# A change to a kernel

A Trainium2 kernel in Tile. Each change is traced through the code before it is run; then its result is given, and at the end why.

## The inputs

The reference program's inputs, by name, type and shape:

~~~text
x: float32 [4, 8, 512, 512]
L0_conv_Wq: float32 [512, 512]
L0_conv_bnq_g: float32 [512]
L0_conv_bnq_b: float32 [512]
L0_conv_bnq_m: float32 [512]
L0_conv_bnq_v: float32 [512]
L0_conv_Wk: float32 [512, 512]
L0_conv_bnk_g: float32 [512]
L0_conv_bnk_b: float32 [512]
L0_conv_bnk_m: float32 [512]
L0_conv_bnk_v: float32 [512]
L0_conv_Wv: float32 [512, 512]
L0_conv_bnv_g: float32 [512]
L0_conv_bnv_b: float32 [512]
L0_conv_bnv_m: float32 [512]
L0_conv_bnv_v: float32 [512]
L0_conv_Wp: float32 [512, 512]
L0_conv_bnp_g: float32 [512]
L0_conv_bnp_b: float32 [512]
L0_conv_bnp_m: float32 [512]
L0_conv_bnp_v: float32 [512]
L0_conv_bias_table: float32 [1023, 8]
L0_conv_gate_scale: float32 [512]
L0_conv_gate_shift: float32 [512]
L1_conv_w: float32 [8, 1, 13, 13]
L2_conv_weight: float32 [8, 8, 3, 3]
L2_conv_bias: float32 [8]
L3_conv_weight: float32 [8, 8, 3, 3]
L3_conv_bias: float32 [8]
~~~

## The kernel

This version passes the check below.

~~~python
import math
from contextlib import ExitStack
import numpy as np
import concourse.bass as bass
import concourse.tile as tile
from concourse import bass_isa, mybir
from concourse._compat import with_exitstack
from concourse.masks import make_identity
F32 = mybir.dt.float32
BF16 = mybir.dt.bfloat16
F16 = mybir.dt.float16
F32R = mybir.dt.float32r
AF = mybir.ActivationFunctionType
ALU = mybir.AluOpType
AX = mybir.AxisListType
PSUM = bass.MemoryType.PSUM
P = 128
T, B, N, D, H = 4, 8, 512, 512, 8
DH = D // H
NC = N // P
G = 4
PAIR = B // G
EPS = 1e-5
MAX_Q = 127.0
ROUND = 12582912.0
K1, R1 = 13, 6
PH, NV = 4, D // 4
W1_IN, W1_OUT = 28, 16
W1_N = N // W1_OUT
X1_R, X1_U = N + 2 * R1, (D + 2 * R1) // PH
SHIFTS = 4
K1_P, M1 = W1_IN * PH, W1_OUT * PH
N_PS1 = 4
W2_ROWS = 16
W_IN, W_STEP, W_ALL = 8, 6, 85
N_PAIRS = (W_ALL + 3) // 4
W2_N = 2 * N_PAIRS - 1
HALF = P // 2
RING = 24
def place(q):
    p, c = divmod(q, 4)
    return p, c // 2, (c % 2) ^ (c // 2)
def windows(k):
    p, j = divmod(k, 2)
    every = [(a, 4 * p + 2 * j + (a ^ j)) for a in range(2)]
    return [(a, q) for a, q in every if q < W_ALL]
def valid(q):
    return 0 if q == 0 else 1, W_IN if q == W_ALL - 1 else W_IN - 1
BN = [f"L0_conv_bn{n}_{s}" for n in "qkvp" for s in "gbmv"]
COLS = BN + ["L0_conv_gate_scale", "L0_conv_gate_shift"]
def shape_constants():
    p = np.arange(P)
    block = (p[:, None] // DH == p[None, :] // DH).astype(np.float32)
    mask2 = np.zeros((2, W_IN, B, W2_N, 2), np.float32)
    for k in range(W2_N):
        for a, q in windows(k):
            mask2[a, slice(*valid(q)), :, k] = 1
    group = p % B // PAIR
    ind = (group[:, None] == np.arange(G)).astype(np.float32)
    same = (group[:, None] == group[None, :]).astype(np.float32)
    slide = np.zeros((K1, PH, W1_IN + W1_OUT - 1, PH), np.float32)
    for d in range(K1):
        slide[d, np.arange(PH), W1_OUT - 1 + d, np.arange(PH)] = 1
    eye = np.zeros((P // PH, PH, SHIFTS, W1_OUT, PH), np.float32)
    for o in range(W1_OUT):
        for f in range(PH):
            eye[o + R1, (f + R1) % PH, (f + R1) // PH, o, f] = 1
    c128 = np.concatenate(
        [block, same, ind, mask2.reshape(P, -1), eye.reshape(P, -1)], 1
    )
    c24 = np.zeros((3, B, 2 * W_IN + 1, B), np.float32)
    for dy in range(3):
        c24[dy, np.arange(B), W_IN - 1 + dy, np.arange(B)] = 1
    return c128, slide.reshape(K1, -1), c24.reshape(3 * B, -1)
@with_exitstack
def network(ctx: ExitStack, tc: tile.TileContext, i: dict, out: bass.AP):
    nc = tc.nc
    x_in = i["x"]
    x1d = [[tc.dram_tile([X1_R, PH * X1_U], F32, name=f"x1_{t}_{b}") for b in range(B)] for t in range(T)]
    x2d = [tc.dram_tile([N * B, D], F32, name=f"x2_{t}") for t in range(T)]
    const = ctx.enter_context(tc.tile_pool(name="const", bufs=1))
    small = ctx.enter_context(tc.tile_pool(name="small", bufs=2))
    n_c = i["c128"].shape[1] - SHIFTS * M1
    c128 = const.tile([P, n_c], F32, name="c128")
    nc.gpsimd.dma_start(c128, i["c128"][:, :n_c])
    at = 0
    def part(n):
        nonlocal at
        at += n
        return c128[:, at - n : at]
    block, same, ind = part(P), part(P), part(G)
    mask2 = part(W2_N * 2)
    ident = const.tile([P, P], F32, name="ident")
    make_identity(nc, ident)
    n_half = PAIR * N * 2
    avg = const.tile([P, P], F32, name="avg")
    nc.vector.memset(avg, 1.0 / n_half)
    avg_quarter = const.tile([P, P], F32, name="avg_quarter")
    nc.vector.memset(avg_quarter, 0.5 / n_half)
    avg_same = const.tile([P, P], F32, name="avg_same")
    nc.vector.tensor_scalar_mul(avg_same, same, 1.0 / n_half)
    neg_half = const.tile([P, 4 * G], F32, name="neg_half")
    nc.vector.memset(neg_half, -0.5)
    def group_stats(stats, n_groups, n, mask, weights, psum, name, n_each=D // 2, bufs=2):
        mean, m2 = stats[:, :, :, 1], stats[:, :, :, 2]
        gs = [P, n_groups]
        buf = small.tile([P, n_groups, n], F32, tag="gbuf", name=f"gbuf_{name}")
        part_sum = small.tile(gs, F32, tag="gsum", name=f"gsum_{name}")
        m = small.tile(gs, F32, tag=f"gmean_{bufs}", name=f"gmean_{name}", bufs=bufs)
        r = small.tile(gs, F32, tag=f"grstd_{bufs}", name=f"grstd_{name}", bufs=bufs)
        masks = mask.unsqueeze(1).to_broadcast([P, n_groups, n]) if mask is not None else None
        def over_partitions(src):
            nc.vector.tensor_reduce(part_sum, src, AX.X, ALU.add)
            ps = psum.tile(gs, F32, tag="misc", name=f"gps_{name}")
            nc.tensor.matmul(ps, lhsT=weights, rhs=part_sum, start=True, stop=True)
            return ps
        if mask is None:
            nc.vector.tensor_copy(m, over_partitions(mean))
        else:
            nc.vector.tensor_mul(buf, mean, masks)
            nc.vector.tensor_copy(m, over_partitions(buf))
        nc.vector.tensor_sub(buf, mean, m.unsqueeze(2).to_broadcast([P, n_groups, n]))
        nc.vector.tensor_mul(buf, buf, buf)
        nc.vector.scalar_tensor_tensor(
            buf, m2, 1.0 / n_each, buf, op0=ALU.mult, op1=ALU.add
        )
        if mask is not None:
            nc.vector.tensor_mul(buf, buf, masks)
        nc.vector.tensor_scalar_add(r, over_partitions(buf), EPS)
        nc.gpsimd.tensor_tensor(r, r, neg_half[:, :n_groups], op=ALU.pow)
        return m, r
    r1 = const.tile([P, G, T], F32, name="r1")
    mr1 = const.tile([P, G, T], F32, name="mr1")
    st1 = [const.tile([P, T, PAIR, NC, 2, 6], F32, name=f"st1_{g}") for g in range(G)]
    band1d = tc.dram_tile([K1_P, B * SHIFTS * M1], F32, name="band1d")
    def norm1(g, psum):
        m, r = group_stats(
            st1[g].rearrange("p t b c k (h z) -> p t (b c k h) z", z=3), T, PAIR * NC * 4, None,
            avg_quarter, psum, f"x1_{g}", n_each=D // 4,
        )
        nc.vector.tensor_copy(r1[:, g, :], r)
        nc.vector.tensor_mul(mr1[:, g, :], m, r)
    with ExitStack() as s:
        layer0(s, tc, i, x_in, x1d, ident, block, avg, group_stats, st1, norm1, band1d)
    def pool(name, bufs=1, **where):
        return tc.tile_pool(name=name, bufs=bufs, reuse_waits="tile", **where)
    late = ctx.enter_context(pool("late", side="right"))
    st2 = late.tile([P, T, B, W1_N // 2 // N_PS1, 6], F32, name="st2")
    m2 = late.tile([P, T, G], F32, name="m2")
    r2 = late.tile([P, T, G], F32, name="r2")
    most = late.tile([P, G], F32, name="most")
    early = {
        "x": ctx.enter_context(pool("x2", 6, side="right")),
        "u": ctx.enter_context(pool("u2", 4, side="right")),
        "y": ctx.enter_context(pool("y2", 2, side="right")),
        "o": ctx.enter_context(pool("o3", 6, side="right")),
    }
    with ExitStack() as s:
        ps_1 = s.enter_context(pool("ps_2", space=PSUM))
        layer1 = Layer1(s, tc, i, x1d, x2d, avg, group_stats, r1, mr1, st2, m2, r2, most, band1d, ps_1, pool)
        layer1.group(0)
        for g in range(1, G):
            if g == 1:
                norm1(G - 1, ps_1)
                w23 = weights23(tc, i, late, early["y"], ps_1, ident)
            layer1.group(g)
        layer1.next_norm(G - 1)
    with ExitStack() as s:
        layers23(
            s, tc, x2d, out, ident, ind, mask2, avg_same, group_stats, m2, r2, most, w23, early, pool
        )
def layer0(s, tc, i, x_in, x1d, ident, block, avg, group_stats, st1, norm1, band1d):
    nc = tc.nc
    half_scale = 0.5 / math.sqrt(D)
    ps_mm = s.enter_context(tc.tile_pool(name="ps_mm", bufs=2, space=PSUM))
    ps_b = s.enter_context(tc.tile_pool(name="ps_b", bufs=2, space=PSUM))
    ps_1 = s.enter_context(tc.tile_pool(name="ps_1", bufs=1, space=PSUM))
    wpool = s.enter_context(tc.tile_pool(name="w0", bufs=1))
    wT = {n: wpool.tile([P, NC, D], F32, name=f"w_{n}") for n in "vkq"}
    c_twice = {n: wpool.tile([P, D], F32, name=f"c2_{n}") for n in "vkp"}
    toep = [wpool.tile([P, H, NC * P + N - P], BF16, name=f"toep_{j}") for j in range(3)]
    wpT = [wpool.tile([P, NC, D], F32R, name=f"wp_{j}") for j in range(2)]
    cols = wpool.tile([P, len(COLS), NC], F32, name="cols")
    a_half = wpool.tile([P, 4, NC], F32, name="a_half")
    c_half = wpool.tile([P, 4, NC], F32, name="c_half")
    xp = s.enter_context(tc.tile_pool(name="x0", bufs=10))
    small0 = s.enter_context(tc.tile_pool(name="s0", bufs=4))
    x1p = s.enter_context(tc.tile_pool(name="x1p", bufs=2))
    state = s.enter_context(tc.tile_pool(name="state", bufs=1))
    work = s.enter_context(tc.tile_pool(name="work", bufs=1))
    def load_weights(n):
        nc.scalar.dma_start(wT[n], i[f"wT_{n}"].rearrange("(c p) e -> p c e", p=P))
    nc.scalar.dma_start(cols.rearrange("p a b -> p (a b)"), i["cols"])
    bn = cols[:, :16, :].rearrange("p (n s) c -> p n s c", s=4)
    ones = wpool.tile([P, P], F32, name="ones")
    nc.vector.memset(ones, 1.0)
    def batch_norms():
        neg_half = wpool.tile([P, 4, NC], F32, name="nh0")
        nc.vector.memset(neg_half, -0.5)
        nc.vector.tensor_scalar_add(a_half, bn[:, :, 3, :], EPS)
        nc.gpsimd.tensor_tensor(a_half, a_half, neg_half, op=ALU.pow)
        nc.vector.tensor_mul(a_half, a_half, bn[:, :, 0, :])
        nc.vector.tensor_scalar_mul(a_half, a_half, 0.5)
        c = c_half[:, :3, :]
        nc.vector.scalar_tensor_tensor(
            c, bn[:, :3, 2, :], -1.0, a_half[:, :3, :], op0=ALU.mult, op1=ALU.mult
        )
        nc.vector.scalar_tensor_tensor(
            c, bn[:, :3, 1, :], 0.5, c, op0=ALU.mult, op1=ALU.add
        )
    def along_free(cols):
        ps = ps_mm.tile([P, D], F32, tag="mm", name="ps_free")
        for c in range(NC):
            diag = work.tile([P, P], F32, tag="diag", name="diag", bufs=2)
            nc.vector.tensor_scalar_mul(diag, ident, cols[:, c : c + 1])
            nc.tensor.matmul(
                ps[:, c * P : (c + 1) * P], lhsT=ones, rhs=diag, start=True, stop=True
            )
        return ps
    def phases(x):
        return x.rearrange("p (v g) -> p g v", g=PH)
    def prepare_in(n):
        j = "qkvp".index(n)
        scale = along_free(a_half[:, j, :])
        for k in range(NC):
            nc.vector.tensor_mul(wT[n][:, k, :], wT[n][:, k, :], scale)
        return nc.scalar.mul(c_twice[n], along_free(c_half[:, j, :]), 2.0).ins
    def prepare_bias():
        n_u = toep[0].shape[2]
        table = i["table"]
        hankel = state.tile([P, 2, n_u], F32, tag="h_o", name="hankel")
        rest = state.tile([P, 2, n_u], F32, tag="h_p", name="rest")
        for h in range(H):
            src, r = hankel[:, h % 2, :], rest[:, h % 2, :]
            nc.scalar.dma_start(
                src, bass.AP(table.tensor, h * (2 * N - 1), [[1, P], [1, n_u]])
            )
            dst = [w[:, h, :] for w in toep]
            nc.scalar.copy(dst[0], src[:, ::-1])
            nc.vector.tensor_sub(r, src[:, ::-1], dst[0])
            nc.scalar.copy(dst[1], r)
            nc.vector.tensor_sub(r, r, dst[1])
            nc.scalar.copy(dst[2], r)
    def load_out():
        wp32 = work.tile([P, NC, D], F32, tag="so", name="wp32")
        nc.scalar.dma_start(wp32, i["wT_p"].rearrange("(c p) e -> p c e", p=P))
        return wp32
    def prepare_out(wp32):
        gate_scale, gate_shift = cols[:, 16, :], cols[:, 17, :]
        shift = ps_1.tile([P, NC], F32, tag="misc", name="shift")
        for e in range(NC):
            for k in range(NC):
                nc.tensor.matmul(
                    shift[:, e : e + 1],
                    lhsT=wp32[:, k, e * P : (e + 1) * P],
                    rhs=gate_shift[:, k : k + 1],
                    start=k == 0,
                    stop=k == NC - 1,
                )
        c = c_half[:, 3, :]
        nc.vector.tensor_sub(c, shift, bn[:, 3, 2, :])
        nc.vector.tensor_mul(c, c, a_half[:, 3, :])
        nc.vector.scalar_tensor_tensor(c, bn[:, 3, 1, :], 0.5, c, op0=ALU.mult, op1=ALU.add)
        nc.scalar.mul(
            c_twice["p"].rearrange("p (g v) -> p g v", g=PH), phases(along_free(c)), 2.0
        )
        scale = work.tile([P, D], F32, tag="v", name="scale_p", bufs=3)
        nc.scalar.copy(scale, along_free(a_half[:, 3, :]))
        for k in range(NC):
            wp = work.tile([P, D], F32, tag="v", name="wp_k", bufs=3)
            nc.vector.scalar_tensor_tensor(
                wp.rearrange("p (g v) -> p g v", g=PH), phases(wp32[:, k, :]),
                gate_scale[:, k : k + 1], phases(scale), op0=ALU.mult, op1=ALU.mult,
            )
            nc.scalar.copy(wpT[0][:, k, :], wp)
            nc.vector.tensor_sub(wp, wp, wpT[0][:, k, :].bitcast(F32))
            nc.scalar.copy(wpT[1][:, k, :], wp)
    def load_x(b, t, name):
        got = []
        for c in range(NC):
            xt = xp.tile([P, D], F32, tag="x", name=f"{name}_{b}_{t}_{c}")
            nc.sync.dma_start(xt, x_in[t, b, c * P : (c + 1) * P, :])
            got.append(xt)
        return got
    def count(xt, stats, pair):
        for c in range(NC):
            nc.vector.bn_stats(stats[:, pair, c, :], xt[c])
    def norm_of(g, t, stats):
        return group_stats(
            stats.rearrange("p b c (h z) -> p (b c h) z", z=3).unsqueeze(1), 1, PAIR * NC * 2,
            None, avg, ps_1, f"x0_{g}_{t}", bufs=2 * T + 1,
        )
    def new_stats(g, t):
        return small0.tile([P, PAIR, NC, 6], F32, tag="st0", name=f"st0_{g}_{t}")
    def fire(v, h, t, c_col, spikes):
        nc.vector.tensor_scalar(spikes, v, 1.0, None, op0=ALU.is_ge)
        if t < T - 1:
            nc.vector.scalar_tensor_tensor(v, v, 1.0, v, op0=ALU.is_lt, op1=ALU.mult)
            if c_col is None:
                nc.scalar.mul(h, v, 0.5)
            else:
                nc.scalar.activation(h, v, AF.Identity, bias=c_col, scale=0.5)
    def neuron_q(ps, c, t, spikes):
        a_col, c_col = a_half[:, 0, c : c + 1], c_half[:, 0, c : c + 1]
        h = h_of["q"][:, c, :]
        v = work.tile([P, N], F32, tag="v", name="v_q", bufs=3)
        if t == 0:
            nc.vector.tensor_scalar(v, ps, a_col, c_col, op0=ALU.mult, op1=ALU.add)
        else:
            nc.vector.scalar_tensor_tensor(v, ps, a_col, h, op0=ALU.mult, op1=ALU.add)
        fire(v, h, t, c_col, spikes)
    def potential(ps, n, c, t):
        before = c_twice[n] if t == 0 else h_of[n][:, c, :]
        v = work.tile([P, D], F32, tag="v", name=f"v_{n}", bufs=3)
        op = nc.vector.scalar_tensor_tensor(v, before, 0.5, ps, op0=ALU.mult, op1=ALU.add)
        potentials.append(op.ins)
        return v
    def keep(v, n, c, t):
        if t < T - 1:
            h = h_of[n][:, c, :]
            nc.vector.scalar_tensor_tensor(h, v, 1.0, v, op0=ALU.is_lt, op1=ALU.mult)
            nc.gpsimd.tensor_add(h, h, c_twice[n])
    def transposed(xt, k, m, r):
        ps = ps_1.tile([P, N], F32, tag="xT", name="ps_xT", bufs=2)
        for c in range(NC):
            nc.tensor.transpose(
                ps[:, c * P : (c + 1) * P], xt[c][:, k * P : (k + 1) * P], ident
            )
        xk = work.tile([P, N], F32, tag="xn", name="xn", bufs=6)
        nc.vector.tensor_scalar(xk, ps, m, r, op0=ALU.subtract, op1=ALU.mult)
        return xk
    def new_spikes():
        return {
            "q": work.tile([P, NC, N], F16, tag="q", name="q"),
            "k": work.tile([P, NC, D], BF16, tag="k", name="k"),
            "v": work.tile([P, NC, D], BF16, tag="vtok", name="vtok"),
        }
    def project_in(n, c, xn, got, t):
        ps = ps_mm.tile([P, D], F32, tag="mm", name="ps_in")
        cut = slice(c * P, (c + 1) * P)
        for k in range(NC):
            lhsT, rhs = (wT["q"][:, k, cut], xn[k]) if n == "q" else (xn[k][:, cut], wT[n][:, k, :])
            mm = nc.tensor.matmul(ps, lhsT=lhsT, rhs=rhs, start=k == 0, stop=k == NC - 1)
        if n == "q":
            neuron_q(ps, c, t, got["q"][:, c, :])
        else:
            v = potential(ps, n, c, t)
            nc.vector.tensor_scalar(got[n][:, c, :], v, 1.0, None, op0=ALU.is_ge)
            keep(v, n, c, t)
        return mm.ins
    def attend(got, t):
        q, k, v = got["q"], got["k"], got["v"]
        kv = ps_1.tile([P, NC, P], F32, tag="misc", name="ps_kv")
        for j in range(NC):
            cut = slice(j * P, (j + 1) * P)
            for c in range(NC):
                nc.tensor.matmul(
                    kv[:, j, :], lhsT=k[:, c, cut], rhs=v[:, c, cut],
                    start=c == 0, stop=c == NC - 1,
                )
        kvb = work.tile([P, NC, P], F16, tag="kvb", name="kvb")
        nc.vector.tensor_mul(kvb, kv, block.unsqueeze(1).to_broadcast([P, NC, P]))
        spikes = work.tile([P, NC, N], F32R, tag="so", name="so")
        for j in range(NC):
            pa = ps_1.tile([P, N], F32, tag="pa", name="ps_a")
            pb = ps_b.tile([P, N], F32, tag="pb", name="ps_b")
            for two in range(2):
                out = slice(two * DH, (two + 1) * DH)
                nc.tensor.matmul(
                    pa[out, :], lhsT=kvb[:, j, out], rhs=q[:, j, :], start=True, stop=True
                )
            for c in range(NC):
                u = P * (NC - 1 - c)
                for z in range(3):
                    for two in range(2):
                        h = 2 * j + two
                        nc.tensor.matmul(
                            pb[two * DH : (two + 1) * DH, :],
                            lhsT=v[:, c, h * DH : (h + 1) * DH],
                            rhs=toep[z][:, h, u : u + N],
                            start=c == 0 and z == 0,
                            stop=c == NC - 1 and z == 2,
                        )
            h = h_of["o"][:, j, :]
            w = work.tile([P, N], F32, tag="v", name="v_o", bufs=3)
            if t == 0:
                nc.scalar.mul(w, pa, half_scale)
            else:
                nc.vector.scalar_tensor_tensor(
                    w, pa, half_scale, h, op0=ALU.mult, op1=ALU.add
                )
            nc.vector.scalar_tensor_tensor(w, pb, 0.5, w, op0=ALU.mult, op1=ALU.add)
            fire(w, h, t, None, spikes[:, j, :])
        return spikes
    def project_out(so, c, xt, b, t):
        dst = x1d[t][b]
        last = D + 2 * R1 - 1
        ps = ps_mm.tile([P, D], F32, tag="mm", name="ps_out")
        for k in range(NC):
            for z in range(2):
                nc.tensor.matmul(
                    ps, lhsT=so[:, k, c * P : (c + 1) * P], rhs=wpT[z][:, k, :],
                    start=k == 0 and z == 0, stop=k == NC - 1 and z == 1,
                )
        v = potential(ps, "p", c, t)
        x1 = x1p.tile([P, PH, X1_U], F32, tag="x1", name=f"x1s_{b}_{t}_{c}")
        by_phase = xt.rearrange("p (v g) -> p g v", g=PH)
        for z in range(2):
            f, u = (2 * z + R1) % PH, (2 * z + R1) // PH
            own = x1[:, f : f + 2, u : u + NV]
            two = slice(2 * z, 2 * z + 2)
            nc.vector.scalar_tensor_tensor(
                own, v.rearrange("p (g v) -> p g v", g=PH)[:, two, :], 1.0,
                by_phase[:, two, :], op0=ALU.is_ge, op1=ALU.add,
            )
            nc.vector.bn_stats(st1[b // PAIR][:, t, b % PAIR, c, z, :], own)
        keep(v, "p", c, t)
        for f in range(PH):
            right = D + R1 + (f - R1 - D) % PH
            for first, end, mirror in ((f, R1, 2 * R1), (right, last + 1, 2 * (last - R1))):
                n = len(range(first, end, PH))
                u, fm, um = first // PH, (mirror - first) % PH, (mirror - first) // PH
                nc.gpsimd.tensor_copy(
                    x1[:, f, u : u + n], x1[:, fm, um - n + 1 : um + 1][:, ::-1]
                )
        flat = x1.rearrange("p f u -> p (f u)")
        at = R1 + c * P
        nc.gpsimd.dma_start(dst[at : at + P, :], flat)
        for n in range(R1):
            if c == 0:
                nc.scalar.dma_start(dst[n : n + 1, :], flat[R1 - n : R1 - n + 1, :])
            if c == NC - 1:
                row = P - 1 - R1 + n
                nc.scalar.dma_start(dst[X1_R - 1 - n : X1_R - n, :], flat[row : row + 1, :])
    steps = [(b, t) for b in range(B) for t in range(T)]
    last = len(steps) - 1
    norms, xs, xns = {}, {}, {}
    potentials = []
    def statistics(g, t, pair, xt):
        key = g, t
        if pair == 0:
            norms[key] = new_stats(g, t)
        count(xt, norms[key], pair)
        if pair == PAIR - 1:
            norms[key] = norm_of(g, t, norms[key])
    def transpose(n, k):
        if n <= last:
            b, t = steps[n]
            xns.setdefault(n, []).append(transposed(xs[n], k, *norms[b // PAIR, t]))
            if k == NC - 1:
                del xs[n]
    def load(n):
        if n <= last:
            xs[n] = load_x(*steps[n], "x")
    load(0)
    bands1(tc, i, band1d, ps_mm, work, state)
    load_weights("v")
    statistics(0, 0, 0, xs[0])
    statistics(0, 0, 1, load_x(1, 0, "xs"))
    batch_norms()
    load_weights("k")
    load_weights("q")
    for k in range(NC):
        transpose(0, k)
    prepare_in("v")
    first = [prepare_in("k")]
    h_of = {n: state.tile([P, NC, N], F32, tag=f"h_{n}", name=f"h_{n}") for n in "vkq"}
    for n in range(-1, last + 1):
        b, t = steps[max(n, 0)]
        if n >= 0:
            with tc.issue_after(did) if n == 0 else ExitStack():
                so = attend(spikes, t)
            residual = load_x(b, t, "xr")
        if n + 1 <= last:
            spikes = new_spikes()
            g, j = divmod(n + 1, PAIR * T)
            if n >= 0:
                load(n + 2)
            if j == 2 and g > 0:
                norm1(g - 1, ps_1)
            if g == 0 and n >= 0 and n + 2 < T:
                statistics(0, n + 2, 0, xs[n + 2])
                statistics(0, n + 2, 1, load_x(1, n + 2, "xs"))
            if g + 1 < G:
                t_next, pair = divmod(j, PAIR)
                statistics(
                    g + 1, t_next, pair, load_x((g + 1) * PAIR + pair, t_next, "xs")
                )
        for a, name in enumerate("vkq"):
            for c in range(NC):
                if n + 1 <= last:
                    did = project_in(name, c, xns[n + 1], spikes, steps[n + 1][1])
                if (n, name, c) == (-1, "v", 0):
                    first += [did, potentials[0]]
                    with ExitStack() as behind:
                        for op in first:
                            behind.enter_context(tc.issue_after(op))
                        load(1)
                        statistics(0, 1, 0, xs[1])
                        statistics(0, 1, 1, load_x(1, 1, "xs"))
                if n >= 0 and a < 2 and c % 2:
                    project_out(so, 2 * a + c // 2, residual[2 * a + c // 2], b, t)
                if a == 2 and c % 2:
                    transpose(n + 2, c // 2)
        if n + 1 <= last:
            del xns[n + 1]
        for k in range(2, NC):
            transpose(n + 2, k)
        if n < 0:
            with ExitStack() as behind:
                for op in first:
                    behind.enter_context(tc.issue_after(op))
                prepare_bias()
                prepare_out(load_out())
            for name in "op":
                h_of[name] = state.tile([P, NC, N], F32, tag=f"h_{name}", name=f"h_{name}")
def bands1(tc, i, band1d, psum, work, state):
    nc = tc.nc
    n_w, n_c = K1 + 2 * (PH - 1), i["c13"].shape[1]
    both = work.tile([K1, n_c + B * n_w], F32, tag="q", name="c13")
    c13 = both[:, :n_c]
    nc.scalar.dma_start(c13, i["c13"])
    w1 = both[:, n_c:].rearrange("k (c d) -> k c d", c=B)
    nc.vector.memset(w1, 0.0)
    taps = w1[:, :, PH - 1 : PH - 1 + K1]
    nc.scalar.dma_start(taps, i["w1"].rearrange("k (c d) -> k c d", c=B))
    band = state.tile([K1_P, B, SHIFTS, M1], F32, tag="h_q", name="band1")
    n_r = 4
    n_s = SHIFTS * PH
    c13 = c13.rearrange("k (f j) -> k f j", f=PH)
    for r0 in range(0, W1_OUT, n_r):
        ps = psum.tile([K1_P, n_r, B, n_s], F32, tag="mm", name="ps_band")
        for r in range(r0, r0 + n_r):
            at = (W1_OUT - 1 - r) * PH
            for f in range(PH):
                nc.tensor.matmul(
                    ps[:, r - r0, :, :].rearrange("p c z -> p (c z)"),
                    lhsT=c13[:, f, at : at + K1_P],
                    rhs=w1[:, :, f : f + n_s],
                    start=f == 0,
                    stop=f == PH - 1,
                )
        for z in range(SHIFTS):
            copy = nc.vector.tensor_copy if z % 2 else nc.scalar.copy
            copy(
                band[:, :, z, r0 * PH : (r0 + n_r) * PH].rearrange("p c (r o) -> p c r o", o=PH),
                ps[:, :, :, z * PH : (z + 1) * PH].rearrange("p r c o -> p c r o")[:, :, :, ::-1],
            )
    nc.scalar.dma_start(band1d, band.rearrange("p c s m -> p (c s m)"))
class Layer1:
    def __init__(
        self, s, tc, i, x1d, x2d, avg, group_stats, r1, mr1, st2, m2, r2, most, band1d, ps_1, pool
    ):
        nc = tc.nc
        self.__dict__.update(
            nc=nc, x1d=x1d, x2d=x2d, avg=avg, group_stats=group_stats, r1=r1, mr1=mr1, st2=st2, m2=m2,
            r2=r2, most=most, ps_1=ps_1,
        )
        self.ps_c = s.enter_context(pool("ps_c", 4, space=PSUM))
        wpool = s.enter_context(pool("w1"))
        self.xp = s.enter_context(pool("x1", 3))
        self.bp = s.enter_context(pool("bt1", 2))
        self.op = s.enter_context(pool("o1", 2))
        self.ends = {}
        self.band = wpool.tile([K1_P, B, SHIFTS, M1], F32, name="band1")
        nc.sync.dma_start(self.band.rearrange("p c s m -> p (c s m)"), band1d)
        self.eye = wpool.tile([K1_P, SHIFTS, M1], F32, name="eye")
        n_eye = SHIFTS * M1
        nc.sync.dma_start(
            self.eye.rearrange("p s m -> p (s m)"), i["c128"][:K1_P, i["c128"].shape[1] - n_eye :]
        )
        taps = wpool.tile([K1, B, K1], F32, name="taps")
        nc.sync.dma_start(taps, i["w1"].rearrange("k (c d) -> k c d", c=B))
        rows = wpool.tile([K1, B], F32, name="w1_rows")
        nc.vector.tensor_reduce(rows, taps, AX.X, ALU.add)
        ones = wpool.tile([K1, P], F32, name="ones")
        nc.vector.memset(ones, 1.0)
        ps = ps_1.tile([P, B], F32, tag="misc", name="ps_sum")
        nc.tensor.matmul(ps, lhsT=ones, rhs=rows, start=True, stop=True)
        self.w_sum = wpool.tile([P, B], F32, name="w_sum")
        nc.vector.tensor_copy(self.w_sum, ps)
    def image(self, g, b, t, off):
        nc = self.nc
        row = PH * X1_U
        n_half = W1_N // 2
        hi, lo = self.ends[g]
        src = self.x1d[t][b]
        xt = self.xp.tile([K1_P, W1_N, X1_U], F32, tag="x", name=f"x1_{b}_{t}")
        for q in range(2):
            w0 = q * n_half
            nc.sync.dma_start(
                xt[:, w0 : w0 + n_half, :],
                bass.AP(
                    src.tensor, src.offset + w0 * W1_OUT * row,
                    [[X1_U, K1_P], [W1_OUT * row, n_half], [1, X1_U]],
                ),
            )
        bt = self.bp.tile([K1_P, SHIFTS, M1], F32, tag="bt", name=f"bt_{b}_{t}")
        nc.vector.scalar_tensor_tensor(
            bt, self.band[:, b, :, :], self.r1[:K1_P, g, t : t + 1], self.eye,
            op0=ALU.mult, op1=ALU.add,
        )
        xo = self.op.tile([P, n_half // N_PS1, N_PS1 * NV], F32, tag="xo", name=f"xo1_{b}_{t}")
        for a in range(n_half // N_PS1):
            ps = self.ps_c.tile([P, N_PS1 * NV], F32, tag="conv", name="ps_conv1")
            for z in range(SHIFTS):
                for q in range(2):
                    w0 = q * n_half + a * N_PS1
                    nc.tensor.matmul(
                        ps[q * M1 : (q + 1) * M1, :],
                        lhsT=bt[:, z, :],
                        rhs=xt[:, w0 : w0 + N_PS1, z : z + NV],
                        start=z == 0,
                        stop=z == SHIFTS - 1,
                    )
            nc.scalar.activation(xo[:, a, :], ps, AF.Identity, bias=off[:, t : t + 1])
            at = b % PAIR
            nc.vector.bn_stats(self.st2[:, t, b, a, :], xo[:, a, :])
            nc.vector.tensor_reduce(hi[:, t, at, a : a + 1], xo[:, a, :], AX.X, ALU.max)
            nc.vector.tensor_reduce(lo[:, t, at, a : a + 1], xo[:, a, :], AX.X, ALU.min)
        dst = self.x2d[t]
        for q in range(2):
            for f in range(PH):
                engine = nc.gpsimd if f % 2 else nc.scalar
                engine.dma_start(
                    bass.AP(
                        dst.tensor, dst.offset + (q * n_half * W1_OUT * B + b) * D + f * NV,
                        [[B * D, W1_OUT], [W1_OUT * B * D, n_half], [1, NV]],
                    ),
                    xo[q * M1 + f : (q + 1) * M1 : PH, :, :].rearrange("p a (w v) -> p (a w) v", v=NV),
                )
    def group(self, g):
        nc = self.nc
        n_a = W1_N // 2 // N_PS1
        self.ends[g] = [
            self.bp.tile([P, T, PAIR, n_a], F32, tag=name, name=f"{name}_{g}") for name in ("hi", "lo")
        ]
        for b in range(g * PAIR, (g + 1) * PAIR):
            off = self.bp.tile([P, T], F32, tag="off", name=f"off_{b}")
            nc.vector.tensor_scalar(
                off, self.mr1[:, g, :], self.w_sum[:, b : b + 1], -1.0, op0=ALU.mult, op1=ALU.mult
            )
            for t in range(T):
                self.image(g, b, t, off)
                if g > 0 and b % PAIR == 0 and t == 0:
                    self.next_norm(g - 1)
    def next_norm(self, g):
        nc = self.nc
        n_a = W1_N // 2 // N_PS1
        m, r = self.group_stats(
            self.st2[:, :, g * PAIR : (g + 1) * PAIR].rearrange(
                "p t b k (h z) -> p t (b k h) z", z=3
            ),
            T, PAIR * n_a * 2, None, self.avg, self.ps_1, f"x2_{g}",
        )
        nc.vector.tensor_copy(self.m2[:, :, g], m)
        nc.vector.tensor_copy(self.r2[:, :, g], r)
        every = [P, T, PAIR * n_a]
        hi, lo = (x.rearrange("p t b a -> p t (b a)") for x in self.ends.pop(g))
        nc.vector.tensor_sub(hi, hi, m.unsqueeze(2).to_broadcast(every))
        nc.vector.tensor_sub(lo, m.unsqueeze(2).to_broadcast(every), lo)
        nc.vector.tensor_tensor(hi, hi, lo, op=ALU.max)
        nc.vector.tensor_mul(hi, hi, r.unsqueeze(2).to_broadcast(every))
        nc.vector.tensor_reduce(self.most[:, g : g + 1], hi, AX.XY, ALU.max)
def weights23(tc, i, pool, scratch, ps_1, ident):
    nc = tc.nc
    def col(name, n=1):
        return pool.tile([P, n], F32, name=name)
    n_taps = 3 * B
    w = {}
    c24 = pool.tile([n_taps, i["c24"].shape[1]], F32, name="c24")
    nc.scalar.dma_start(c24, i["c24"])
    w2 = pool.tile([n_taps, n_taps], F32, name="w2t")
    nc.scalar.dma_start(w2, i["w2"])
    w3 = pool.tile([n_taps, n_taps], F32, name="w3t")
    nc.scalar.dma_start(w3, i["w3"])
    w["b2"], b3 = col("b2"), col("b3")
    nc.scalar.dma_start(w["b2"], i["b2"])
    nc.scalar.dma_start(b3, i["b3"])
    w["b23"] = col("b23")
    nc.vector.tensor_add(w["b23"], w["b2"], b3)
    def banded(taps, dtype, name, firsts):
        band = pool.tile([P, len(firsts), 3, HALF], dtype, name=name)
        for b, first in enumerate(firsts):
            ps = ps_1.tile([P, W_IN, n_taps], F32, tag="misc", name=f"ps_{name}")
            for row in range(W_IN):
                at = (W_IN - first - row) * B
                for a in range(2):
                    nc.tensor.matmul(
                        ps[a * HALF : (a + 1) * HALF, row, :], lhsT=c24[:, at : at + HALF],
                        rhs=taps, start=True, stop=True,
                    )
            for dx in range(3):
                nc.vector.tensor_copy(
                    band[:, b, dx, :].rearrange("p (r c) -> p r c", c=B),
                    ps[:, :, dx * B : (dx + 1) * B],
                )
        return band
    w["band3"] = band3 = banded(w3, F32, "band3", (-1, 1))
    w["sum3"] = pool.tile([P, 2, HALF], F32, name="sum3")
    nc.vector.tensor_add(w["sum3"], band3[:, :, 0, :], band3[:, :, 1, :])
    nc.vector.tensor_add(w["sum3"], w["sum3"], band3[:, :, 2, :])
    w["eye3"] = pool.tile([P, 2, 3, HALF], F32, name="eye3")
    nc.vector.memset(w["eye3"], 0.0)
    nc.vector.tensor_add(
        w["eye3"][:, 0, 1, B:], ident[:, : HALF - B], ident[:, HALF : P - B]
    )
    nc.vector.tensor_add(
        w["eye3"][:, 1, 1, : HALF - B], ident[:, B:HALF], ident[:, HALF + B :]
    )
    wall = scratch.tile([P, 2, D], F32, tag="y", name="wall")
    wall = wall.rearrange("p n d -> p (n d)")[:, : n_taps * n_taps]
    nc.scalar.dma_start(wall, bass.AP(i["w2"].tensor, 0, [[0, P], [1, n_taps * n_taps]]))
    w["sw"] = sw = col("sw")
    nc.vector.tensor_reduce(sw, wall, AX.X, ALU.max, apply_absolute_value=True)
    nc.vector.reciprocal(sw, sw)
    nc.vector.tensor_scalar_mul(sw, sw, MAX_Q)
    nc.vector.tensor_scalar_mul(w2, w2, sw[:n_taps])
    nc.vector.tensor_scalar(w2, w2, MAX_Q, -MAX_Q, op0=ALU.min, op1=ALU.max)
    nc.vector.tensor_scalar(w2, w2, ROUND, ROUND, op0=ALU.add, op1=ALU.subtract)
    w["band2"] = banded(w2, BF16, "band2", (0,))
    w["xq"] = [pool.tile([P, 2, D + 4], BF16, name=f"xq_{j}") for j in range(3)]
    for xq in w["xq"]:
        nc.gpsimd.memset(xq, 0.0)
    w["st3"] = [pool.tile([P, W2_N, 6], F32, name=f"st3_{j}") for j in range(2)]
    for st3 in w["st3"]:
        nc.gpsimd.memset(st3, 0.0)
    w["inv"] = col("inv")
    w["m"], w["r"] = col("m_own", T), col("r_own", T)
    w["mr"] = col("mr_own", T)
    return w
def layers23(
    s, tc, x2d, out, ident, ind, mask2, avg_same, group_stats, m2, r2, most, w, early, pool
):
    nc = tc.nc
    ps_1 = s.enter_context(pool("ps_3", space=PSUM))
    ps_2 = s.enter_context(pool("ps_q", 3, space=PSUM))
    ps_3 = s.enter_context(pool("ps_r", 4, space=PSUM))
    wpool = s.enter_context(pool("w2", 2))
    one = wpool.tile([P, 1], F32, name="most_1")
    nc.vector.tensor_reduce(one, most, AX.X, ALU.max)
    ps = ps_1.tile([1, P], F32, tag="misc", name="ps_most")
    nc.tensor.transpose(ps, one, ident)
    top = wpool.tile([1, 1], F32, name="top")
    nc.vector.tensor_reduce(top, ps, AX.X, ALU.max)
    nc.vector.reciprocal(top, top)
    nc.vector.tensor_scalar_mul(top, top, MAX_Q)
    ones = wpool.tile([1, P], F32, name="ones_1")
    nc.vector.memset(ones, 1.0)
    ps = ps_1.tile([P, 1], F32, tag="misc", name="ps_top")
    nc.tensor.matmul(ps, lhsT=ones, rhs=top, start=True, stop=True)
    sx = wpool.tile([P, 1], F32, name="sx")
    nc.vector.tensor_copy(sx, ps)
    nc.vector.tensor_mul(w["inv"], sx, w["sw"])
    nc.vector.reciprocal(w["inv"], w["inv"])
    for mine, src in ((w["m"], m2), (w["r"], r2)):
        own = wpool.tile([P, T, G], F32, tag="own", name="own")
        nc.vector.tensor_mul(own, src, ind.unsqueeze(1).to_broadcast([P, T, G]))
        nc.vector.tensor_reduce(mine, own, AX.X, ALU.add)
    nc.vector.tensor_scalar_mul(w["r"], w["r"], sx)
    nc.vector.scalar_tensor_tensor(
        w["mr"], w["m"], -1.0, w["r"], op0=ALU.mult, op1=ALU.mult
    )
    x3 = s.enter_context(pool("x3")).tile([P, 2 * RING, D + 2], F32, name="x3")
    def tiles(p):
        return [k for k in (2 * p, 2 * p + 1) if k < W2_N]
    def slot(t, p):
        return 2 * ((t * N_PAIRS + p) % RING)
    ahead, ready = {}, {}
    def load(t, p):
        ahead[t, p] = xt = early["x"].tile([P, 2, D], F32, tag="x", name=f"x2_{t}_{p}")
        src = x2d[t]
        first, second = (dict(windows(k)) for k in (2 * p, 2 * p + 1))
        for a, q in first.items():
            n = 2 if a in second else 1
            step = second[a] - q if n == 2 else 1
            nc.sync.dma_start(
                xt[a * HALF : (a + 1) * HALF, :n, :],
                bass.AP(
                    src.tensor, src.offset + q * W_STEP * B * D,
                    [[D, HALF], [step * W_STEP * B * D, n], [1, D]],
                ),
            )
    def quantise(t, p):
        n, n_p = len(tiles(p)), HALF * len(windows(tiles(p)[-1]))
        x = ahead.pop((t, p))[:n_p, :n, :]
        u = early["u"].tile([P, 2, D], F32, tag="u", name="u2")
        y = early["y"].tile([P, 2, D], F32, tag="y", name="y2")
        nc.gpsimd.tensor_copy(
            u[:n_p, :n, :].rearrange("p n (v g) -> p n v g", g=PH),
            x.rearrange("p n (g v) -> p n v g", g=PH),
        )
        nc.scalar.activation(
            y[:n_p, :n, :], u[:n_p, :n, :], AF.Identity, bias=w["mr"][:n_p, t : t + 1],
            scale=w["r"][:n_p, t : t + 1],
        )
        xq = w["xq"][(t * N_PAIRS + p) % 3]
        nc.vector.tensor_scalar(
            xq[:n_p, :n, 2 : D + 2], y[:n_p, :n, :], ROUND, ROUND, op0=ALU.add, op1=ALU.subtract
        )
        ready[t, p] = u, xq
    def layer2(t, p):
        ks = tiles(p)
        n_p = HALF * len(windows(ks[-1]))
        u, xq = ready.pop((t, p))
        s0 = slot(t, p)
        st3 = w["st3"][t % 2]
        for j, k in enumerate(ks):
            ps = ps_2.tile([P, D], F32, tag="conv2", name="ps_conv2")
            for dx in range(3):
                for a, _ in windows(k):
                    half = slice(a * HALF, (a + 1) * HALF)
                    mm = nc.tensor.matmul(
                        ps[half, :], lhsT=w["band2"][half, 0, dx, :], rhs=xq[half, j, dx + 1 : dx + 1 + D],
                        start=dx == 0, stop=dx == 2,
                    )
            own = x3[:n_p, s0 + j, 1 : D + 1]
            nc.vector.scalar_tensor_tensor(
                own, ps[:n_p, :], w["inv"][:n_p], u[:n_p, j, :], op0=ALU.mult, op1=ALU.add
            )
            nc.vector.bn_stats(st3[:n_p, k, :], own)
        return mm.ins
    pairs = x3[:, :, 1 : D + 1].rearrange("p (n j) d -> p n j d", j=2)
    def halos(t, p0, p1):
        for c in range(4):
            first = max(p0, 1) if c == 0 else p0
            n = min(p1, (W_ALL - c + 3) // 4) - first
            _, j, a = place(c)
            before, j_b, a_b = place(c + 3)
            for q0, q1, n_q in split(t, first, n, before - 1):
                here = pairs[a * HALF : (a + 1) * HALF, q0 : q0 + n_q, j, :]
                there = pairs[a_b * HALF : (a_b + 1) * HALF, q1 : q1 + n_q, j_b, :]
                end = (W_IN - 1) * B
                nc.sync.dma_start(here[:B], there[W_STEP * B : (W_STEP + 1) * B])
                nc.sync.dma_start(there[end : end + B], here[B : 2 * B])
    def split(t, p, n, back):
        while n > 0:
            q0, q1 = slot(t, p) // 2, slot(t, p + back) // 2
            now = min(n, RING - q0, RING - q1)
            yield q0, q1, now
            n, p = n - now, p + now
    def norm3(t):
        st3 = w["st3"][t % 2].rearrange("p k (h z) -> p (k h) z", z=3)
        nc.vector.tensor_scalar_add(st3[:, :, 1], st3[:, :, 1], w["b2"])
        m, r = group_stats(
            st3.unsqueeze(1), 1, W2_N * 2, mask2, avg_same, ps_1, f"x3_{t}"
        )
        zero = wpool.tile([P, 1], F32, tag="zero", name="zero")
        nc.vector.tensor_sub(zero, m, w["b2"])
        band = wpool.tile([P, 2, 3, HALF], F32, tag="band", name="band_t", bufs=1)
        nc.vector.scalar_tensor_tensor(
            band, w["band3"], r, w["eye3"], op0=ALU.mult, op1=ALU.add
        )
        scaled = wpool.tile([P, 1], F32, tag="scaled", name="scaled")
        nc.vector.tensor_mul(scaled, zero, r)
        ps = ps_1.tile([P, 1], F32, tag="misc", name="ps_const")
        for a in range(2):
            half = slice(a * HALF, (a + 1) * HALF)
            nc.tensor.matmul(
                ps[half, :], lhsT=w["sum3"][half, a, :], rhs=scaled[half, :], start=True, stop=True
            )
        const = wpool.tile([P, 1], F32, tag="const", name="const")
        nc.vector.tensor_sub(const, w["b23"], ps)
        return zero, band, const
    def layer3(t, p, zero, band, const):
        ks = tiles(p)
        s0 = slot(t, p)
        n_p = HALF * len(windows(ks[-1]))
        edge = x3[:n_p, s0 : s0 + len(ks), 0 : D + 2 : D + 1]
        nc.gpsimd.tensor_copy(edge, zero[:n_p].unsqueeze(2).to_broadcast([n_p, len(ks), 2]))
        ps = [ps_3.tile([P, D], F32, tag="conv3", name="ps_conv3") for _ in ks]
        for dx in range(3):
            for j, k in enumerate(ks):
                for a, q in windows(k):
                    half = slice(a * HALF, (a + 1) * HALF)
                    b = 1 if q == W_ALL - 1 else a ^ j
                    nc.tensor.matmul(
                        ps[j][b * HALF : (b + 1) * HALF, :], lhsT=band[half, b, dx, :],
                        rhs=x3[half, s0 + j, dx : dx + D],
                        start=dx == 0, stop=dx == 2,
                    )
        for j, k in enumerate(ks):
            q = 4 * p + 2 * j
            used = slice(HALF if q == W_ALL - 1 else 0, P)
            o = early["o"].tile([P, D], F32, tag="o", name="o3")
            nc.scalar.activation(o[used], ps[j][used], AF.Identity, bias=const[used])
            row, n = q * W_STEP + 1, 2 * W_STEP
            at = 2 * B
            if q == 0:
                row, n, at = row - 1, n + 1, at - B
            if q == W_ALL - 1:
                n, at = W_STEP + 1, HALF
            engine = nc.sync if j else nc.scalar
            engine.dma_start(
                out[t, :, row : row + n, :].rearrange("c r w -> r c w"), o[at : at + n * B, :]
            )
    chunks = [0, 11, 19, N_PAIRS]
    n_all = T * N_PAIRS
    for n in range(n_all + N_PAIRS + 1):
        if n < n_all:
            for m in range(6) if n == 0 else [n + 5]:
                if m < n_all:
                    load(*divmod(m, N_PAIRS))
            for m in range(2) if n == 0 else [n + 1]:
                if m < n_all:
                    quantise(*divmod(m, N_PAIRS))
            t, p = divmod(n, N_PAIRS)
            did = layer2(t, p)
            if p + 1 in chunks:
                halos(t, chunks[chunks.index(p + 1) - 1], p + 1)
        if n > N_PAIRS:
            t, p = divmod(n - N_PAIRS - 1, N_PAIRS)
            if p == 0:
                norm = norm_next
            with tc.issue_after(did):
                layer3(t, p, *norm)
        if n < n_all and n % N_PAIRS == N_PAIRS - 1:
            norm_next = norm3(n // N_PAIRS)
def kernel(**inputs):
    import concourse.bacc as bacc
    from concourse.bass_utils import run_bass_kernel_spmd
    a = {k: np.asarray(v) for k, v in inputs.items()}
    c128, c13, c24 = shape_constants()
    taps = (2, 1, 3, 0)
    arrays = {
        "x": a["x"],
        **{f"wT_{n}": a[f"L0_conv_W{n}"].T for n in "qkvp"},
        "cols": np.stack([a[n] for n in COLS]).reshape(len(COLS), NC, P).transpose(2, 0, 1).reshape(P, -1),
        "table": a["L0_conv_bias_table"].T,
        "w1": a["L1_conv_w"][:, 0].transpose(1, 0, 2).reshape(K1, B * K1),
        "w2": a["L2_conv_weight"].transpose(taps).reshape(3 * B, 3 * B),
        "w3": a["L3_conv_weight"].transpose(taps).reshape(3 * B, 3 * B),
        "b2": np.tile(a["L2_conv_bias"], W2_ROWS)[:, None],
        "b3": np.tile(a["L3_conv_bias"], W2_ROWS)[:, None],
        "c128": c128,
        "c13": c13,
        "c24": c24,
    }
    arrays = {k: np.ascontiguousarray(v) for k, v in arrays.items()}
    nc = bacc.Bacc("TRN2", target_bir_lowering=False, num_devices=1)
    aps = {
        k: nc.dram_tensor(f"in_{k}", v.shape, F32, kind="ExternalInput").ap()
        for k, v in arrays.items()
    }
    out = nc.dram_tensor("out_0", (T, B, N, D), F32, kind="ExternalOutput").ap()
    with tile.TileContext(nc) as tc:
        network(tc, aps, out)
    got = run_bass_kernel_spmd(nc, [{f"in_{k}": v for k, v in arrays.items()}], core_ids=[0])
    return got.results[0]["out_0"]
~~~

## The check

Each version is built for the chip and then run in the instruction-level simulator with its race detector on. The run must end, and the outputs must be finite and agree with the reference within bounds. A version can fail by a data race, a semaphore race, a deadlock, NaN or inf, wrong values, a read of memory that it has not written, or a refusal by the build. The simulator fills memory that was never written with NaN and refuses most reads of bytes that still belong to an earlier tile. Tile gives a tile its slot at its first write; tiles of one tag take their slots in the order in which the code first writes them, while other ready work may be reordered; a deadlock over slots is found when the kernel is built. The race detector takes semaphore waits and drains, with what follows from them, as order. Queue order serves between TensorE's matmuls and transposes, except in the row-tile case below; on another engine it does not order a compute instruction's write after an earlier compute instruction's read, whatever the distance. It also counts as data races, when nothing orders them, two engines on one PSUM bank and 32-partition quadrant, reads included; two matmuls from different row tiles of one tiling mode into one bank and quadrant; and two Pool instructions in which different Q7 cores both read or both write the same 16 partitions, the cores being counted from each operand's start partition. A wait on an engine's compute instruction covers its earlier compute instructions. Most reads of SBUF or PSUM bytes last written under another tensor's name are refused, padding included.

## Change 1, to the kernel above

~~~diff
--- before.py
+++ after.py
@@ -36,7 +36,8 @@
 N_PAIRS = (W_ALL + 3) // 4
 W2_N = 2 * N_PAIRS - 1
 HALF = P // 2
-RING = 24
+LAG = 3
+RING = 23 + LAG
 def place(q):
     p, c = divmod(q, 4)
     return p, c // 2, (c % 2) ^ (c // 2)
@@ -101,7 +102,7 @@
     nc.vector.tensor_scalar_mul(avg_same, same, 1.0 / n_half)
     neg_half = const.tile([P, 4 * G], F32, name="neg_half")
     nc.vector.memset(neg_half, -0.5)
-    def group_stats(stats, n_groups, n, mask, weights, psum, name, n_each=D // 2, bufs=2):
+    def group_steps(stats, n_groups, n, mask, weights, psum, name, n_each=D // 2, bufs=2):
         mean, m2 = stats[:, :, :, 1], stats[:, :, :, 2]
         gs = [P, n_groups]
         buf = small.tile([P, n_groups, n], F32, tag="gbuf", name=f"gbuf_{name}")
@@ -111,14 +112,16 @@
         masks = mask.unsqueeze(1).to_broadcast([P, n_groups, n]) if mask is not None else None
         def over_partitions(src):
             nc.vector.tensor_reduce(part_sum, src, AX.X, ALU.add)
+            yield
             ps = psum.tile(gs, F32, tag="misc", name=f"gps_{name}")
             nc.tensor.matmul(ps, lhsT=weights, rhs=part_sum, start=True, stop=True)
+            yield
             return ps
         if mask is None:
-            nc.vector.tensor_copy(m, over_partitions(mean))
+            nc.vector.tensor_copy(m, (yield from over_partitions(mean)))
         else:
             nc.vector.tensor_mul(buf, mean, masks)
-            nc.vector.tensor_copy(m, over_partitions(buf))
+            nc.vector.tensor_copy(m, (yield from over_partitions(buf)))
         nc.vector.tensor_sub(buf, mean, m.unsqueeze(2).to_broadcast([P, n_groups, n]))
         nc.vector.tensor_mul(buf, buf, buf)
         nc.vector.scalar_tensor_tensor(
@@ -126,9 +129,16 @@
         )
         if mask is not None:
             nc.vector.tensor_mul(buf, buf, masks)
-        nc.vector.tensor_scalar_add(r, over_partitions(buf), EPS)
+        nc.vector.tensor_scalar_add(r, (yield from over_partitions(buf)), EPS)
         nc.gpsimd.tensor_tensor(r, r, neg_half[:, :n_groups], op=ALU.pow)
         return m, r
+    def group_stats(*args, **kwargs):
+        steps = group_steps(*args, **kwargs)
+        while True:
+            try:
+                next(steps)
+            except StopIteration as end:
+                return end.value
     r1 = const.tile([P, G, T], F32, name="r1")
     mr1 = const.tile([P, G, T], F32, name="mr1")
     st1 = [const.tile([P, T, PAIR, NC, 2, 6], F32, name=f"st1_{g}") for g in range(G)]
@@ -167,7 +177,7 @@
         layer1.next_norm(G - 1)
     with ExitStack() as s:
         layers23(
-            s, tc, x2d, out, ident, ind, mask2, avg_same, group_stats, m2, r2, most, w23, early, pool
+            s, tc, x2d, out, ident, ind, mask2, avg_same, group_steps, m2, r2, most, w23, early, pool
         )
 def layer0(s, tc, i, x_in, x1d, ident, block, avg, group_stats, st1, norm1, band1d):
     nc = tc.nc
@@ -730,7 +740,7 @@
     w["mr"] = col("mr_own", T)
     return w
 def layers23(
-    s, tc, x2d, out, ident, ind, mask2, avg_same, group_stats, m2, r2, most, w, early, pool
+    s, tc, x2d, out, ident, ind, mask2, avg_same, group_steps, m2, r2, most, w, early, pool
 ):
     nc = tc.nc
     ps_1 = s.enter_context(pool("ps_3", space=PSUM))
@@ -786,10 +796,11 @@
         x = ahead.pop((t, p))[:n_p, :n, :]
         u = early["u"].tile([P, 2, D], F32, tag="u", name="u2")
         y = early["y"].tile([P, 2, D], F32, tag="y", name="y2")
-        nc.gpsimd.tensor_copy(
-            u[:n_p, :n, :].rearrange("p n (v g) -> p n v g", g=PH),
-            x.rearrange("p n (g v) -> p n v g", g=PH),
-        )
+        for j in range(n):
+            nc.gpsimd.tensor_copy(
+                u[:n_p, j, :].rearrange("p (v g) -> p v g", g=PH),
+                x[:, j, :].rearrange("p (g v) -> p v g", g=PH),
+            )
         nc.scalar.activation(
             y[:n_p, :n, :], u[:n_p, :n, :], AF.Identity, bias=w["mr"][:n_p, t : t + 1],
             scale=w["r"][:n_p, t : t + 1],
@@ -831,8 +842,8 @@
                 here = pairs[a * HALF : (a + 1) * HALF, q0 : q0 + n_q, j, :]
                 there = pairs[a_b * HALF : (a_b + 1) * HALF, q1 : q1 + n_q, j_b, :]
                 end = (W_IN - 1) * B
-                nc.sync.dma_start(here[:B], there[W_STEP * B : (W_STEP + 1) * B])
-                nc.sync.dma_start(there[end : end + B], here[B : 2 * B])
+                nc.gpsimd.dma_start(here[:B], there[W_STEP * B : (W_STEP + 1) * B])
+                nc.gpsimd.dma_start(there[end : end + B], here[B : 2 * B])
     def split(t, p, n, back):
         while n > 0:
             q0, q1 = slot(t, p) // 2, slot(t, p + back) // 2
@@ -842,17 +853,18 @@
     def norm3(t):
         st3 = w["st3"][t % 2].rearrange("p k (h z) -> p (k h) z", z=3)
         nc.vector.tensor_scalar_add(st3[:, :, 1], st3[:, :, 1], w["b2"])
-        m, r = group_stats(
+        m, r = yield from group_steps(
             st3.unsqueeze(1), 1, W2_N * 2, mask2, avg_same, ps_1, f"x3_{t}"
         )
         zero = wpool.tile([P, 1], F32, tag="zero", name="zero")
         nc.vector.tensor_sub(zero, m, w["b2"])
-        band = wpool.tile([P, 2, 3, HALF], F32, tag="band", name="band_t", bufs=1)
+        band = wpool.tile([P, 2, 3, HALF], F32, tag="band", name="band_t")
         nc.vector.scalar_tensor_tensor(
             band, w["band3"], r, w["eye3"], op0=ALU.mult, op1=ALU.add
         )
         scaled = wpool.tile([P, 1], F32, tag="scaled", name="scaled")
         nc.vector.tensor_mul(scaled, zero, r)
+        yield
         ps = ps_1.tile([P, 1], F32, tag="misc", name="ps_const")
         for a in range(2):
             half = slice(a * HALF, (a + 1) * HALF)
@@ -861,7 +873,8 @@
             )
         const = wpool.tile([P, 1], F32, tag="const", name="const")
         nc.vector.tensor_sub(const, w["b23"], ps)
-        return zero, band, const
+        norms[t] = zero, band, const
+        yield
     def layer3(t, p, zero, band, const):
         ks = tiles(p)
         s0 = slot(t, p)
@@ -890,13 +903,13 @@
                 row, n, at = row - 1, n + 1, at - B
             if q == W_ALL - 1:
                 n, at = W_STEP + 1, HALF
-            engine = nc.sync if j else nc.scalar
-            engine.dma_start(
+            nc.sync.dma_start(
                 out[t, :, row : row + n, :].rearrange("c r w -> r c w"), o[at : at + n * B, :]
             )
     chunks = [0, 11, 19, N_PAIRS]
     n_all = T * N_PAIRS
-    for n in range(n_all + N_PAIRS + 1):
+    norms, norm = {}, iter(())
+    for n in range(n_all + N_PAIRS + LAG):
         if n < n_all:
             for m in range(6) if n == 0 else [n + 5]:
                 if m < n_all:
@@ -904,18 +917,18 @@
             for m in range(2) if n == 0 else [n + 1]:
                 if m < n_all:
                     quantise(*divmod(m, N_PAIRS))
-            t, p = divmod(n, N_PAIRS)
-            did = layer2(t, p)
-            if p + 1 in chunks:
-                halos(t, chunks[chunks.index(p + 1) - 1], p + 1)
-        if n > N_PAIRS:
-            t, p = divmod(n - N_PAIRS - 1, N_PAIRS)
-            if p == 0:
-                norm = norm_next
+            did = layer2(*divmod(n, N_PAIRS))
+        next(norm, None)
+        t, p = divmod(n - 1, N_PAIRS)
+        if t < T and p + 1 in chunks:
+            halos(t, chunks[chunks.index(p + 1) - 1], p + 1)
+        if n >= N_PAIRS + LAG:
+            t, p = divmod(n - N_PAIRS - LAG, N_PAIRS)
             with tc.issue_after(did):
-                layer3(t, p, *norm)
+                layer3(t, p, *norms[t])
         if n < n_all and n % N_PAIRS == N_PAIRS - 1:
-            norm_next = norm3(n // N_PAIRS)
+            norm = norm3(n // N_PAIRS)
+        next(norm, None)
 def kernel(**inputs):
     import concourse.bacc as bacc
     from concourse.bass_utils import run_bass_kernel_spmd
~~~

### Trace

1. The hunks, in order.
- `RING` goes from 24 to 26 and `LAG = 3` is new; `x3` becomes [128, 52, 514] fp32.
- `group_stats` becomes the generator `group_steps`, yielding after each reduce and each matmul, with a wrapper that drains it. Tags `gbuf`, `gsum`, `gmean_{bufs}`, `grstd_{bufs}`, PSUM `misc`.
- `layers23` receives `group_steps`.
- `quantise`: the Pool copy is split per `j`.
- `halos`: DMAs move from `nc.sync` to `nc.gpsimd`.
- `norm3` becomes a generator; tag `band` goes from one slot to two; results go to `norms[t]`.
- `layer3`: all stores on `nc.sync`.
- Main loop: new range, halos one trip later, `layer3` lagging by `N_PAIRS + LAG`, two `next(norm, None)` per trip.

2. Constants. `N_PAIRS = (85 + 3) // 4 = 22`, `W2_N = 43`, `n_all = 88`. The old range was 88 + 22 + 1 = 111 trips, n = 0..110. Its `layer3` ran for `n > 22` on index n − 23, which covers 0..87, all 88 pairs.

3. Wrapper. `group_stats` calls `next` until `StopIteration` and returns `end.value`, the pair `(m, r)`. The instruction order for layers 0 and 1 is the same as before, since each generator is drained in one go.

4. Does `norms[t]` exist when `layer3` needs it? Take t = 0, generator made at n = 21.
- n = 21, final `next`: bias add on `st3`, mask multiply, reduce; yield 1.
- n = 22, first: matmul into `misc`; yield 2. Second: copy to `m`, variance, reduce; yield 3.
- n = 23, first: matmul; yield 4. Second: `r`, pow, `zero`, `band`, `scaled`; yield 5.
- n = 24, first: `ps_const` matmuls, `const`, `norms[0] = ...`; yield 6. Second: exhausted, the default returns None.
`layer3(0, 0)` comes at n = 25, after the assignment. For t = 3 the generator starts at n = 87 and finishes at n = 90; `layer3(3, 0)` is at n = 25 + 66 = 91. No `KeyError` arises.

5. `misc` in `ps_3` has one slot. Each `gps` tile is written at a first `next` and read at the second `next` of the same trip. In between come only `halos`, which uses no PSUM, and `layer3`, which uses `conv3`. `ps_const` is written and read within one step, so the slot is always released before the next writer.

6. `st3[t % 2]`: norm3(0) last reads `mean` and `m2` at n = 22. `layer2` at n = 22 writes `st3[1]`, and `st3[0]` is rewritten from n = 44. The reads see step 0's statistics.

7. Tags `zero`, `band`, `const`, two slots each. For t = 1 they are written at n = 45 and 46, while `layer3(0, p)` runs until n = 46 and reads the t = 0 tiles. With one `band` slot that would be a cycle; the dropped `bufs=1` gives two. For t = 2 the writes at n = 67, 68 take the t = 0 slots, free since n = 46. Two live tiles per tag, two slots.

8. Ring. Pair index m is written by `layer2` at trip m into slot 2·(m % 26) and read by `layer3` at trip m + 25. It is overwritten by `layer2` at trip m + 26. At n = 25: `layer2` writes ring position 25, `layer3` reads position 0. At n = 26: `layer2` overwrites position 0, already read. Tile orders that write after the read, as both are accesses to the one tile `x3`.

9. Halos. With `divmod(n - 1, 22)` they fire at p + 1 in {11, 19, 22}, so at n = 22t + 11, + 19, + 22. At n = 0, `divmod(-1, 22) = (-1, 21)`, and `t < T` holds with `p + 1 = 22` in `chunks`. So `halos(-1, 19, 22)` is called on the first trip.

10. That call by hand. c = 0: `first = 19`, `n = min(22, 22) - 19 = 3`; `place(0) = (0, 0, 0)`, `place(3) = (0, 1, 0)`, `back = -1`. In `split`, `slot(-1, 19) // 2 = (-22 + 19) % 26 = 23` and `slot(-1, 18) // 2 = 22`; `now = min(3, 3, 4) = 3`. `here` is `pairs[0:64, 23:26, 0, :]`, `there` is `pairs[0:64, 22:25, 1, :]`. The first DMA is `nc.gpsimd.dma_start(here[:B], there[W_STEP * B : (W_STEP + 1) * B])`, which reads partitions 48..55 of `x3` rows 45, 47, 49.

11. Who has written those bytes? At n = 0 the only writer of `x3` is `layer2(0, 0)`, into rows 0 and 1. `x3` has no memset. Rows 45, 47, 49 are first written at n = 22, 23, 24. The pool `x3` opens after layer 0 and layer 1 have closed their pools, and at 52 × 514 × 4 = 106,912 bytes per partition it lies over space those pools used. The read therefore meets bytes last written under another tensor's name, which the check refuses. The old code took `t, p = divmod(n, N_PAIRS)` inside `if n < n_all`, where t was never negative. The calls for c = 1, 2, 3 read ring positions 23..25 (c = 1..3 stop at p1 limit 21, positions 23, 24) likewise unwritten. This happens on every schedule.

12. If the read went through, the copied garbage would land in rows that `layer2` later overwrites on all 128 partitions at n = 22..25, so it would not reach the output by itself. The fault is the read.

13. Regular halos. `halos(0, 19, 22)` at n = 22 follows `layer2` of pair 21 (n = 21) and precedes `layer3(0, 18)` at n = 43. `halos(0, 0, 11)` at n = 11 precedes `layer3(0, 0)` at 25. For t = 3 the last fires at n = 88, `divmod(87, 22) = (3, 21)`, as required. Pool may issue these plain copies; each has 8 × n_q runs of 2 KiB, at most 88 descriptors.

14. The range. `n_all + N_PAIRS + LAG = 113`, n = 0..112, with index n − 25 = 0..87. The last is `divmod(87, 22) = (3, 21)`; every pair is stored.

15. Space. `x3` grows by 4 × 2,056 = 8,224 bytes and `band` by 2 × 3 × 64 × 4 = 1,536. Right side: `x2` 6 × 4,096 = 24,576; `u2` 16,384; `y2` 8,192; `o3` 12,288; `late` about 3,072 (`st2`) + 3 × 2,064 (`xq`) + 2 × 1,032 (`st3`) + 1,536 + 1,536 + 512 + 384 + 544 and small columns, near 17,000. That is about 78,500. Left: `x3` 106,912; `const` about 1,384 + 2,048 + 64 + 4 × 1,536 = 9,700; `small` about 2,000; `w2` about 4,500. The total is near 201,500 bytes against about 208 KiB (212,992) in the Trainium skill, SBUF — State Buffer. It fits with some 11,000 to spare.

16. The split Pool copies. Both read partitions 0..n_p of `x` and write partitions 0..n_p of `u`, each operand starting at partition 0, so the same Q7 core serves the same 16 partitions in both. The halves `j` are disjoint bytes. The Pool rule of the check is not met.

17. Stores on `nc.sync` read `o` after the activation through Tile's wait and write disjoint rows of `out`, with the indices unchanged.

18. Weighing. The build should succeed: space fits, slots form no cycle, and the stray call has in-range indices. The generator timing, ring and range all close. The one certain fault is `halos(-1, 19, 22)` at n = 0, reading `x3` rows that nothing has written under that name, on the first trip of layers 2 and 3. A refusal by the builder is a lesser possibility. The forecast is a refused read of unwritten or stale memory.

Verdict before the run: it reads memory that it has not written, or goes out of bounds (chance of passing: 6 in 100).

### Result

The version read memory that it had not written, or went out of bounds.

~~~text
RuntimeError: Attempt to read data for sbuf tensor x3_17443 (id: 1758) accessed memory that's potentially conflicting with
  - x_7_3_2_14065 (line 291, id: 1512)
  - xr_7_2_1_14495 (line 291, id: 1545)
  - xr_7_2_2_14497 (line 291, id: 1546)
  - xr_7_2_3_14499 (line 291, 
~~~

## Trying a fix

Steps 9 to 11 found this: the refused read of x3 is the stray halos(-1, 19, 22), and x_7_3_2, xr_7_2_1 and xr_7_2_2 are layer 0 tiles. The message is cut after xr_7_2_3. A repair can exclude negative t where halos is called.

~~~diff
--- before.py
+++ after.py
@@ -921,5 +921,5 @@
         next(norm, None)
         t, p = divmod(n - 1, N_PAIRS)
-        if t < T and p + 1 in chunks:
+        if 0 <= t < T and p + 1 in chunks:
             halos(t, chunks[chunks.index(p + 1) - 1], p + 1)
         if n >= N_PAIRS + LAG:
~~~

At n = 0 the pair is (-1, 21), so the guard drops only that call. The twelve regular calls remain, the last at n = 88, and each reads pairs that layer2 wrote on an earlier trip. No slot, byte or instruction is added. What remains is a second fault behind the early stop, in the 26-position ring, the split norm3 or the Pool halo DMAs; the counts for all three close, so a pass is likely. Chance of passing: 88 in 100.

The patched version passed the check.

The pass confirms that the stray call was the fault and that the ring, the split `norm3` and the Pool halo DMAs hold together in one build; no run tested those hunks one by one. The patched version was not run on a chip. The bound cures the fault, adds no order and gives up no part of the change. A lower bound on `n` in the same condition would serve as well.

## Why change 1 failed

The deciding rule is the check's: most reads of bytes last written under another tensor's name are refused, and this DMA's read of `x3` is one of them. In the kernel before the change, `halos` took t from `divmod(n, N_PAIRS)` under `if n < n_all`, which is never negative.

By the code only the checker objects: the stale copies land in ring positions 22..25, which `layer2` overwrites before `layer3` reads them (not run on a chip).

The trace in hindsight. Step 9 decided it by running the first trip; steps 10 and 11 followed it to unwritten rows. One slip in step 11: "c = 1, 2, 3 read ring positions 23..25". These calls have n = 21 − 19 = 2 and touch positions 23 and 24, as its own parenthesis says; position 25 is touched only for c = 0. That `x3` "lies over space those pools used" was inferred, and the message confirms it with layer 0's tiles. The first run already settles step 18's doubt about a build refusal, and shows that the space of step 15 suffices. The patched version keeps the generator timing, ring and Pool copies of steps 4 to 8 and 16, and passes. One claim in step 7 is false, though: "With one `band` slot that would be a cycle". The kernel before the change has one `band` slot, writes the `band` of t = 1 at the end of n = 43 and reads that of t = 0 in `layer3(0, 21)` at n = 44, and it passes, since other ready work may be reordered.

To carry over. When a step of a software-pipelined loop is delayed by indexing with `n - 1`, run the first trip by hand: Python's `divmod` and `%` turn −1 into valid-looking ring indices, so the guard needs a lower bound as well as an upper one.
